# A change to a kernel

A Trainium2 kernel in raw Bass. Each change is traced through the code before it is run; then its result is given, and at the end why.

## The inputs

From the reference program:

~~~python
kernel_name = 'mk_macaron_d2_jaxref_r4_a1a2ec'
~~~

The reference program's inputs, by name, type and shape:

~~~text
L0_attn_x: float32 [8, 512, 256]
L0_attn_Wv: float32 [256, 256]
L0_attn_Wk: float32 [256, 256]
L0_attn_bk: float32 [256]
L0_attn_Wq: float32 [256, 256]
L0_attn_bq: float32 [256]
L0_attn_Wo: float32 [256, 256]
L0_ffn_w_gate: float32 [704, 256]
L0_ffn_w_up: float32 [704, 256]
L0_ffn_w_down: float32 [256, 704]
L1_attn_wq: float32 [256, 256]
L1_attn_aq: float32 [16, 256]
L1_attn_bq: float32 [256, 16]
L1_attn_wk: float32 [256, 256]
L1_attn_ak: float32 [16, 256]
L1_attn_bk: float32 [256, 16]
L1_attn_wv: float32 [256, 256]
L1_attn_av: float32 [16, 256]
L1_attn_bv: float32 [256, 16]
L1_attn_wo: float32 [256, 256]
L1_attn_ao: float32 [16, 256]
L1_attn_bo: float32 [256, 16]
L1_ffn_gamma_x: float32 [256]
L1_ffn_gamma_slot: float32 [256]
L1_ffn_slot_embeds: float32 [8, 128, 256]
L1_ffn_w1: float32 [256, 1024]
L1_ffn_w2: float32 [1024, 256]
~~~

## The kernel

This version passes the check below. Parts that the changes do not touch are left out, as marked.

~~~python
from contextlib import ExitStack
import numpy as np
import concourse.bass as bass
from concourse import mybir
B, T, D, P = 8, 512, 256, 128
NT = T // P
F, FC = 704, 6
FH = F // 2
NS, HID = 1024, 1024
NH, HD = 16, 16
# ... lines 11 to 17 stand in the diff
SLS, VA = 16.0, 16.0
C_ID, C_OUT, C_BF = 0, 128, 129
# ... lines 20 to 53 left out
def at_a1(b):
    return AT["a1", b]
A1_GROUPS = [(t, j0, GROUP[t]) for t in range(NT) for j0 in range(0, 4, GROUP[t])]
NG = len(A1_GROUPS)
# ... lines 58 to 68 stand in the diff
A0_GROUPS = (((0,), P), ((1,), P), ((3, 2), 0))
def a0_columns(kb):
    return {0: (0, 0, 0), 1: (1, 0, 4 * P), 3: (2, 0, 7 * P), 2: (2, P, 8 * P)}[kb] + ((NT - kb) * P,)
# ... lines 72 to 78 stand in the diff
W_N = {k: i + 1 for i, k in enumerate(W_GROUPS)}
W_L = {k: i + 1 for i, k in enumerate(k for k in W_GROUPS if k[0] != "lora")}
# ... lines 81 to 86 left out
def shape_constants():
# ... lines 88 to 97 left out
    for h in range(2):
        for side in range(2):
            rows = slice(64 * side, 64 * side + 64)
# ... lines 101 to 109 left out
    def wait_ge(self, name, value):
        if value <= 0:
            return
        if self.notes is not None:
            self.notes.append(("wait", name, value))
        elif self.seen.get(name, 0) < value:
            self.eng.wait_ge(self.sems[name], value)
            self.seen[name] = value
    def tick(self):
        self.own += 1
        return self.own
# ... lines 121 to 123 left out
    def take(self, key, choice):
        if self.q.notes is not None:
            self.q.notes.append(("take", key, choice))
        else:
            for i in self.spots[key]:
                if i in self.free:
                    self.q.wait_ge(*self.free[i])
    def after(self, key, name, value):
        if self.q.notes is not None:
            self.q.notes.append(("after", key, name, value))
        else:
            for i in self.spots[key]:
                self.free[i] = (name, value)
# ... lines 137 to 142 left out
    def then_inc(self, sem, by=1):
        self.notes[-1][3:5] = [self.names[id(sem)], by]
# ... lines 145 to 153 left out
    def matmul(self, out, l, r, start, stop):
        n = self.each(out, 4 if l.dtype == mybir.dt.float32 else 1)
        tiles = 2 if l.shape[0] <= P // 2 else 1
        return self.note(max(25, n / 2.4 + 2.5) / tiles, None, n * l.shape[0] / P)
    def transpose(self, out, src, ident):
        return self.note(109 * src.shape[0] / P, None, 2 * src.shape[0])
    def activation(self, out, src, func, scale=1.0, bias=0.0, accum_out=None):
        plain = func in (mybir.ActivationFunctionType.Copy, mybir.ActivationFunctionType.Identity, mybir.ActivationFunctionType.Abs,
                         mybir.ActivationFunctionType.Square)
        rows = sum(not isinstance(z, (int, float)) for z in (scale, bias))
        return self.note((155 if accum_out is None else 345) + 100 * rows + self.each(out, 0.87), None if plain else func)
    def far(self, *aps):
        return any(z.name == "psum" for z in aps)
    def tensor_copy(self, out, src):
        return self.vec(out, 0.53 if not self.far(out, src) else 1.04, not self.far(out, src))
    def tensor_tensor(self, out, l, r, op):
        return self.note(900, port=True) if op == mybir.AluOpType.pow else self.vec(out, port=not self.far(out, l, r))
    def tensor_scalar(self, out, src, *args):
        return self.note(150 + self.each(out, 3.75)) if self.kind == "pool" else self.vec(out, 0.55, not self.far(out, src))
    def scalar_tensor_tensor(self, out, l, c, r, *args):
        return self.vec(out, port=not self.far(out, l, r))
# ... lines 175 to 182 left out
    def memset(self, out, *args):
        return self.vec(out)
    def dma_start_transpose(self, out, src):
        return self.note(1290, None, 2.0 * out.shape[0] * self.each(out))
    def dma_start(self, out, src, **kw):
        return self.note(635, None, out.shape[0] * self.each(out) * (2 if out.dtype == mybir.dt.float16 else 4))
# ... lines 189 to 193 left out
        self.due, self.lead, self.needs, self.take, self.table = due, [], [], None, None
# ... lines 195 to 238 left out
    for _ in range(ROUNDS):
# ... lines 240 to 246 left out
    for _ in range(TRIES):
# ... lines 248 to 257 left out
    for i, (key, _, needs) in enumerate(done):
# ... lines 259 to 264 left out
    for i, (key, _, _) in enumerate(done):
# ... lines 266 to 347 left out
        _, _, i, n, piece = entry
# ... lines 349 to 409 left out
    for part in parts:
# ... lines 411 to 413 left out
def chain(stage, n):
    for i in range(n):
        yield from stage(i)
def bc(ap, n):
# ... lines 418 to 420 left out
def build(nc, a):
    f32, bf16, f16 = mybir.dt.float32, mybir.dt.bfloat16, mybir.dt.float16
    ALU, ACT, AX = mybir.AluOpType, mybir.ActivationFunctionType, mybir.AxisListType.X
    ctx = ExitStack()
    with ctx:
        def sb(name, shape, dt, st=ctx):
            return st.enter_context(nc.sbuf_tensor(name, shape, dt))
        s = {}
        for name in (
# ... lines 430 to 435 left out
                "a0_xn", "a0_xT", "a0_xh", "a0_xl", "a0_pj", "a0_sg", "a0_qh", "a0_ql", "a0_kh", "a0_kl",
# ... lines 437 to 444 stand in the diff
                "f1_si", "f1_ss", "f1_sl2", "f1_sx", "f1_ex", "f1_uh", "f1_ul", "f1_t0", "f1_t1", "f1_z", "f1_w1",
# ... lines 446 to 456 left out
        w1 = [sb(f"f1w1{n}", [P, 2, HID], f16) for n in "hl"]
# ... lines 458 to 464 left out
        s2 = sb("f1s2", [P, 2, 3, NT], f32)
# ... lines 466 to 468 left out
        mr1 = sb("f1mr", [P, P], bf16)
# ... lines 470 to 478 stand in the diff
        wd = [sb(f"wd{n}", [P, FC, D], f16, stA) for n in "hl"]
        f0 = {"xh": sb("f0xh", [P, 2, D], f32, stA), "Yx": sb("f0Yx", [P, 2 * D], f32, stA), "Mx": sb("f0Mx", [P, 2 * D], f32, stA),
# ... lines 481 to 487 stand in the diff
        bias0 = sb("a0b", [P, 2, 2], f32, stB)
        decay = sb("a0d", [P, C_END - C_MASK], f32, stB)
        gx = sb("gx", [P, D], f32, stB)
        a0 = {"kf": sb("a0kf", [P, 2, T], f32, stB), "qf": sb("a0qf", [P, 2, T], f32, stB), "af": sb("a0af", [P, 2, T], f32, stB)}
# ... lines 492 to 503 left out
        e1 = sb("f1e", [P, 2, 2, NT, 2 * P], f16, stD)
        eT = sb("f1eT", [P, 2, 2, 4, T], f16, stD)
        u = sb("f1u", [P, 2, 512], f32, stD)
        xn = sb("f1xn", [P, NT, D], f32, stD)
# ... lines 508 to 514 stand in the diff
        pr1 = sb("f1pr", [P, 2, 8, D], f16, stD)
        ctx.callback(stA.close)
        ctx.callback(stD.close)
# ... lines 518 to 526 left out
        psum = ctx.enter_context(nc.psum_tensor("psum", [P, 8, 512], f32))
# ... lines 528 to 532 left out
        def spot(key):
# ... lines 534 to 539 stand in the diff
            if key[0] in ("gate", "up"):
# ... lines 541 to 547 left out
            if key[0] == "down":
                m, part = divmod(key[1], 2)
# ... lines 550 to 562 left out
        def sync(e, q, banks):
            def load(b):
# ... lines 565 to 572 left out
            def weights():
                yield 0.0
                for nm in ("gate", "up"):
                    e.dma_start(raw[nm].rearrange("p (c d) -> p c d", d=D),
                                a["L0_ffn_w_" + nm][0:5 * P, :].rearrange("(c p) d -> p c d", p=P)).then_inc(s["w_dma" + nm[0]], 16)
                yield 0.2
                e.dma_start(cst[:, :], a["consts"][:, 0:C_ALL]).then_inc(s["w_dmac"], 16)
                for i, nm in enumerate(("gate", "up")):
                    e.dma_start(raw["tail"][:, i * D:(i + 1) * D], a["L0_ffn_w_" + nm][5 * P:F, :]).then_inc(s["w_dmat"], 16)
                e.dma_start(raw["down"].rearrange("p (m n) -> p m n", m=2),
                            a["L0_ffn_w_down"].rearrange("(m p) n -> p m n", p=P)).then_inc(s["w_dmad"], 16)
                yield 1.0
                e.dma_start(decay[:, :], a["consts"][:, C_MASK:C_END]).then_inc(s["w_dma2"], 16)
                for key in "qkvo":
                    e.dma_start(raw0[key].rearrange("p (k n) -> p k n", k=2),
                                a["L0_attn_W" + key].rearrange("(k p) n -> p k n", p=P)).then_inc(s["w_dma2"], 16)
                for i, nm in enumerate(("L0_attn_bq", "L0_attn_bk")):
                    e.dma_start(bias0[:, i, :], a[nm].rearrange("(k p) -> p k", p=P),
                                allow_slow_non_contiguous=True).then_inc(s["w_dma2"], 16)
                e.dma_start(gslot, a["L1_ffn_gamma_slot"].partition_broadcast(P)).then_inc(s["w_dma2"], 16)
                e.dma_start(gx[:, :], a["L1_ffn_gamma_x"].partition_broadcast(P)).then_inc(s["w_dma2"], 16)
                e.dma_start(g1[:, :], a["L1_ffn_gamma_x"].rearrange("(k p) -> p k", p=P),
                            allow_slow_non_contiguous=True).then_inc(s["w_dma2"], 16)
                e.dma_start(raw_w1.rearrange("p (k n) -> p k n", k=2),
                            a["L1_ffn_w1"].rearrange("(k p) n -> p k n", p=P)).then_inc(s["w_dma2"], 16)
                yield 45.0
                q.wait_ge("w_dma2", 176)
                q.wait_ge("w_T", W_N["down", 3])
                e.dma_start(raw_w2.rearrange("p (j d) -> p j d", d=D),
                            a["L1_ffn_w2"].rearrange("(j p) d -> p j d", p=P)).then_inc(s["w_dma2"], 16)
                e.dma_start(raw_se.rearrange("p (j d) -> p j d", d=D),
                            a["L1_ffn_slot_embeds"].rearrange("e t d -> (e t) d").rearrange("(j p) d -> p j d", p=P)).then_inc(s["w_dma2"], 16)
                yield 100.0
                q.wait_ge("w_T", W_N["se", 3])
                for n, key in enumerate("qkvo"):
                    e.dma_start(a1raw[:, n, :, :], a["L1_attn_w" + key].rearrange("(k p) d -> p k d", p=P)).then_inc(s["w_dma3"], 16)
                    e.dma_start(a1b[:, n, :, :], a["L1_attn_b" + key].rearrange("(k p) r -> p k r", p=P)).then_inc(s["w_dma3"], 16)
                    e.dma_start(a1low[:, n, 0:D], a["L1_attn_a" + key]).then_inc(s["w_dma3"], 16)
            def a1_moves(b):
                S = at_a1(b)
# ... lines 613 to 635 stand in the diff
                q.wait_ge("f1_nh", j + 1)
# ... lines 637 to 642 left out
            def f1_slots(j):
                S = at_f1(j)
                for jp in range(4):
# ... lines 646 to 653 stand in the diff
                for n in range(8):
                    t, hf = divmod(n, 2)
# ... lines 656 to 658 left out
                    e.dma_start_transpose(eT[:, hf, :, :, qrows(t)].rearrange("p m i s -> p (m i) s"),
                                          ub[:, hf, :, :].rearrange("p m n -> p (m n)")).then_inc(s[f"f1_t{hf}"], 16)
# ... lines 661 to 669 left out
            def f0_hidden(f):
                S = at_f0(f)
                for t in range(NT):
                    ft = 4 * f + t
                    yield S + 10.0 + 10.0 * t + 14.6
                    q.wait_ge("w_k", 4)
                    q.wait_ge("f0_hl", ft + 1)
                    q.wait_ge("f0_dn", ft - 1)
                    e.dma_start_transpose(f0["hT"][:, t % 2, :, :].rearrange("p m (c n) -> p (m c) n", c=FC),
                                          hhl[:, t % 2, :, :].rearrange("p m n -> p (m n)")).then_inc(s[f"f0_h{t % 2}"], 16)
# ... lines 680 to 686 stand in the diff
                banks.take(key, choice)
                return psum[:, spot(key), :]
# ... lines 689 to 692 left out
            def tr(out, src):
                n = src.shape[0]
                return e.transpose(out, src, ident[:n, :n])
            def weights():
# ... lines 697 to 765 left out
            def f0_gate(f):
                S = at_f0(f)
                for t in range(NT):
# ... lines 769 to 771 left out
                    for n in range(4):
                        yield G + 0.9 * n
                        up, hf = divmod(n, 2)
# ... lines 775 to 792 left out
            def f0_down(f):
                S = at_f0(f)
                for t in range(NT):
                    ft = 4 * f + t
                    G = S + 10.0 + 10.0 * t
                    hT = f0["hT"][:, t % 2, :, :]
                    for c in range(FC):
                        if c % 2 == 0:
                            yield G + 18.2 + 0.3 * c
# ... lines 802 to 808 stand in the diff
                    banks.after(("dn", ft), "f0_xu", ft + 1)
            def a0_front(b):
# ... lines 811 to 820 left out
                for g in range(4):
# ... lines 822 to 825 left out
                    W, cs = w0["qk"[i]], slice(c * P, (c + 1) * P)
# ... lines 827 to 831 left out
            def a0_values(b):
# ... lines 833 to 912 left out
            def head_rows(odd, n):
                return slice(64 * odd, 64 * odd + n)
            def masks(turned, out):
                for half in range(2):
                    for odd in range(2):
                        rows, o = head_rows(odd, 64), (2 * turned + half) * P
                        ins = e.matmul(out[odd][:, 64 * half:64 * half + 64], neg[rows, o:o + P], neg[rows, 4 * P:4 * P + 64],
                                       start=False, stop=half == 1)
                return ins
            def a1_first(b):
                S = at_a1(b)
                for c in range(2):
                    for g, (t, j0, n) in enumerate(A1_GROUPS):
# ... lines 926 to 929 left out
                        W = (t + 1) * P
                        key = ("s1", (2 * b + c) * NG + g)
                        banks.take(key, PAIRS[:1])
                        for i in range(n):
                            j = 4 * c + j0 + i
                            sc = [psum[:, spot(key) + odd, i * W:(i + 1) * W] for odd in range(2)]
                            for odd in range(2):
                                rows = head_rows(odd, 48)
# ... lines 938 to 970 stand in the diff
                for c in range(2):
# ... lines 972 to 981 stand in the diff
                            for odd in range(2):
# ... lines 983 to 989 stand in the diff
                            banks.after(("cv", 8 * b + 4 * c + t), "a1_c", 8 * b + 4 * c + t + 1)
            def a1_out(b):
                S = at_a1(b)
                cT = a1["cT"]
                for c in range(2):
                    for t in range(NT):
# ... lines 996 to 998 left out
                        q.wait_ge("a1_c", n + 1)
                        v = bank(("cT", n), ((2,), (3,)))[:, 0:P]
                        tr(v, a1["c"][:, t % 2, :]).then_inc(s["a1_cT"])
# ... lines 1002 to 1010 left out
            def f1_front(j):
                S = at_f1(j)
                for n in range(8):
                    t, hf = divmod(n, 2)
                    yield S + 12.5 + 2.0 * n
                    q.wait_ge("w_l", W_L["se", 3])
# ... lines 1017 to 1023 stand in the diff
                    ins.then_inc(s["f1_lg"])
                    banks.after(("lg", 8 * j + n), "f1_L", 8 * j + n + 1)
# ... lines 1026 to 1032 stand in the diff
                    ins.then_inc(s["f1_dT"])
# ... lines 1034 to 1040 stand in the diff
                S = at_f1(j)
                for jp in range(4):
                    yield S + 36.0 + 8.0 * jp
# ... lines 1044 to 1050 stand in the diff
                            ins = e.matmul(v[:, i * P:(i + 1) * P], idb[:, c:c + 1].broadcast_to([P, P]), mr1[:, :], start=part == 0, stop=part == 1)
                    ins.then_inc(s["f1_bc"])
                    banks.after(("bc", n), "f1_ds", n + 1)
            def f1_slots2(j):
                S = at_f1(j)
                for jp in range(4):
                    E = S + 36.0 + 8.0 * jp
                    n = 4 * j + jp
                    for i in range(2):
                        yield E + 5.6 + 2.5 * i
# ... lines 1061 to 1067 stand in the diff
                            ins = e.matmul(v[:, 0:D + 1], e1[:, jp % 2, 1, t, es], xn_h[:, t, 0:D + 1], start=False, stop=t == NT - 1)
                        ins.then_inc(s["f1_sl"])
                        banks.after(("sl", 2 * n + i), "f1_sl2", 2 * n + i + 1)
            def f1_mlp(j):
                S = at_f1(j)
                for c in range(4):
                    C = S + 50.0 + 20.0 * c
                    for hp in range(4):
                        n = 16 * j + 4 * c + hp
                        for i in range(2):
                            yield C + 1.6 * hp + 0.8 * i
                            if i == 0:
# ... lines 1080 to 1090 stand in the diff
                S = at_f1(j)
                for c in range(4):
                    C = S + 50.0 + 20.0 * c
                    for m in range(2):
                        ms_ = slice(m * P, (m + 1) * P)
                        for k in range(8):
                            if k % 2 == 0:
                                yield C + 11.0 + 2.8 * m + 0.35 * k
                            if m == 0 and k == 0:
                                q.wait_ge("f1_cb", 2 * j)
                                q.wait_ge("f1_w1", 16 * j + 4 * c + 4)
# ... lines 1102 to 1106 left out
            def f1_combine(j):
                S = at_f1(j)
                for tp in range(2):
# ... lines 1110 to 1120 left out
                            ins = three(v[:, i * D:(i + 1) * D], eT[:, k // 4, 0, k % 4, qs], eT[:, k // 4, 1, k % 4, qs], pr1[:, 0, k, :], pr1[:, 1, k, :], k == 0, k == 7)
                    ins.then_inc(s["f1_cb"])
# ... lines 1123 to 1129 stand in the diff
                st, mv, ve, rstd = ln[c]
                return e.activation(out, xb[:, b, t, :], ACT.Identity, bias=rstd[:, 1, t:t + 1], scale=rstd[:, 0, t:t + 1])
            def moments(c, b, name, away):
                st, _, ve, _ = ln[c]
# ... lines 1134 to 1137 left out
                e.activation(ve[:, 1, :], st[:, 0, 0:NT], ACT.Copy, scale=-1.0 / D).then_inc(s["act"])
                q.wait_ge("act", q.tick())
                for t in range(NT):
                    e.activation(away[:, t, :], xb[:, b, t, :], ACT.Square, bias=ve[:, 1, t:t + 1], accum_out=st[:, 1, t:t + 1]).then_inc(s[name + "_sq"])
            def f0_moments(f):
# ... lines 1143 to 1146 left out
            def a0_moments(b):
# ... lines 1148 to 1153 left out
            def weights():
                for i, (key, n) in enumerate(W_FOUR):
                    yield (5.0, 12.0, 19.0, 28.0)[i]
                    rows = slice(0, 64 if key == "tail" else P)
                    q.wait_ge("w_qy", i + 1)
                    e.activation(wq[key][1][rows, :], wq[key][0][rows, :], ACT.Abs, scale=MAGIC).then_inc(s["w_qr"])
# ... lines 1160 to 1273 left out
            def a1_front(b):
                S = at_a1(b)
                for tp in range(2):
# ... lines 1277 to 1284 left out
                    e.activation(a1["xT"][:, 0, :, 2 * tp * P:(2 * tp + 2) * P], psum[:, spot(("a1x", 2 * b + tp)), :].rearrange("p (k n) -> p k n", k=2),
                                 ACT.Copy).then_inc(s["a1_xh"])
                for i in range(4):
# ... lines 1288 to 1293 left out
                        q.wait_ge(f"a1_{'qk'[k]}0", 96 * (b + 1))
# ... lines 1295 to 1312 stand in the diff
                    for g, (t, j0, n) in enumerate(A1_GROUPS):
# ... lines 1314 to 1322 stand in the diff
                    for t in range(NT):
                        n = 8 * b + 4 * c + t
                        A = S + a1_done_at(c, t)
                        cv = psum[:, spot(("cv", n)), 0:8 * VN].rearrange("p (h n) -> p h n", h=8)
                        yield A + 1.2
                        q.wait_ge("a1_ri", n + 1)
                        q.wait_ge("a1_cT", n - 1)
                        e.activation(a1["c"][:, t % 2, :].rearrange("p (h d) -> p h d", d=HD), cv[:, :, HD + 1:VN], ACT.Copy).then_inc(s["a1_c0"])
                        yield A + 3.6
                        q.wait_ge("a1_cT", n + 1)
                        q.wait_ge("a1_o", 4 * (b - 1) + t + 1)
                        e.activation(a1["cT"][:, 0, c, qrows(t)], psum[:, spot(("cT", n)), 0:P], ACT.Copy).then_inc(s["a1_ch"])
            def f1_front(j):
                S = at_f1(j)
                for n in range(8):
                    t, hf = divmod(n, 2)
# ... lines 1339 to 1391 left out
            def f1_mlp(j):
                S = at_f1(j)
                for c in range(4):
                    C = S + 50.0 + 20.0 * c
                    for hp in range(4):
# ... lines 1397 to 1399 left out
                        q.wait_ge("f1_w1", n + 1)
# ... lines 1401 to 1406 left out
                        e.activation(hT1[:, c % 2, 0, 2 * hp:2 * hp + 2, :], g2, ACT.Copy).then_inc(s["f1_hh"])
                    yield C + 17.5
                    q.wait_ge("f1_w2", 4 * j + c + 1)
                    q.wait_ge("f1_cb", 2 * j)
# ... lines 1411 to 1417 stand in the diff
                yield 0.0
                e.memset(mr1[:, :], 0.0).then_inc(s["w_k"])
                yield 8.5
                q.wait_ge("w_dmac", 16)
                e.tensor_copy(idb[:, :], cst[:, C_ID:C_ID + P]).then_inc(s["w_k"])
                for i in range(2):
                    e.memset(hhl[:, i, :, F:FC * P], 0.0).then_inc(s["w_k"])
            def weight_scales():
                for i, (key, w) in enumerate(W_FOUR):
# ... lines 1427 to 1429 left out
                    y, _, sc, rc = (z[0:n, :] for z in wq[key])
# ... lines 1431 to 1604 left out
                    e.scalar_tensor_tensor(x, psum[:, spot(("dn", ft)), 0:D], 0.5 / (HS * WS), x, ALU.mult, ALU.add).then_inc(s["f0_xu"])
# ... lines 1606 to 1632 left out
            def a0_scores(b):
                S = at_a0(b)
                for g, (kbs, m) in enumerate(A0_GROUPS):
# ... lines 1636 to 1646 left out
                    e.tensor_tensor(a0["a"][:, 1, o:o + w], af, a0["a"][:, 0, o:o + w], ALU.subtract).then_inc(s["a0_al"])
# ... lines 1648 to 1654 left out
                        e.scalar_tensor_tensor(x, psum[:, spot(("a0o", 2 * b + tp)), i * D:(i + 1) * D], cst[:, C_OUT:C_OUT + 1], x, ALU.mult, ALU.add).then_inc(s["a0_xu"])
# ... lines 1656 to 1666 stand in the diff
                q.wait_ge("f1_xu", 4 * (b + 1))
                q.wait_ge("f0_xn", 8 * B)
                q.wait_ge("a1_xn", 4 * b)
                normalize("x", b, "ln_ve")
                for tp in range(2):
# ... lines 1672 to 1674 left out
                    e.tensor_tensor(a1["xT"][:, 1, :, ts], psum[:, spot(("a1x", 2 * b + tp)), :].rearrange("p (k n) -> p k n", k=2), a1["xT"][:, 0, :, ts],
                                    ALU.subtract).then_inc(s["a1_xl"])
                for i in range(4):
# ... lines 1678 to 1680 left out
                    e.scalar_tensor_tensor(a1["st"][:, i % 2, 1, :], psum[:, spot(("a1p", 4 * b + i)), :], (0.25, 1.0)[k] / WS,
                                           a1["st"][:, i % 2, 0, :], ALU.mult, ALU.subtract).then_inc(s["a1_sl"])
                for t in range(NT):
                    yield S + 18.0 + 1.2 * t
                    q.wait_ge("a1_vh", 4 * b + t + 1)
                    e.scalar_tensor_tensor(a1["V"][:, b % 2, t, :, HD + 1:VN], psum[:, spot(("a1v", 4 * b + t)), 0:D].rearrange("p (h d) -> p h d", d=HD),
                                           VA / WS, a1["V"][:, b % 2, t, :, 0:HD], ALU.mult, ALU.subtract).then_inc(s["a1_vl"])
            def a1_max(b):
                S = at_a1(b)
                for c in range(2):
                    nm = a1["nm"][:, c, :, :]
# ... lines 1692 to 1713 stand in the diff
                    for g, (t, j0, n) in enumerate(A1_GROUPS):
                        i = (2 * b + c) * NG + g
# ... lines 1716 to 1723 stand in the diff
                for c in range(2):
                    for t in range(NT):
                        n = 8 * b + 4 * c + t
                        A = S + a1_done_at(c, t)
                        cv = psum[:, spot(("cv", n)), 0:8 * VN].rearrange("p (h n) -> p h n", h=8)
# ... lines 1729 to 1731 left out
                        q.wait_ge("a1_av", (2 * b + c) * NG + a1_last_group(t) + 1)
                        e.reciprocal(ri, cv[:, :, HD]).then_inc(s["a1_ri"])
                        yield A + 1.7
                        q.wait_ge("a1_c0", n + 1)
                        e.tensor_tensor(cs, cv[:, :, 0:HD], c3, ALU.add).then_inc(s["a1_ca"])
                        q.wait_ge("a1_ca", n + 1)
                        e.tensor_tensor(c3, cs, bc(ri, HD), ALU.mult).then_inc(s["a1_c"])
# ... lines 1739 to 1800 left out
                    e.tensor_reduce(mn[:, 4 * hf:4 * hf + 4], psum[:, spot(("dT", 2 * j + hf)), :].rearrange("p (i s) -> p i s", i=4), AX, ALU.max).then_inc(s["f1_mn"])
# ... lines 1802 to 1823 left out
                    e.tensor_tensor(d3, Lg[:, :, jp * 256:(jp + 1) * 256], psum[:, spot(("bc", n)), 0:2 * P].unsqueeze(1).broadcast_to([P, NT, 2 * P]),
                                    ALU.subtract).then_inc(s["f1_ds"])
# ... lines 1826 to 1841 left out
                        e.scalar_tensor_tensor(sb16[:, 1, :, i, :], psum[:, spot(("sl", 2 * n + i)), 0:D].rearrange("p (k n) -> p k n", k=2), si[:, i:i + 1],
                                               sb16[:, 0, :, i, :], ALU.mult, ALU.subtract).then_inc(s["f1_sl2"])
# ... lines 1844 to 1875 left out
        def gpsimd(e, q, banks):
# ... lines 1877 to 1897 left out
            def weights():
                yield 0.0
                e.memset(pw[:, 0:4], -0.5).then_inc(s["w_pw"])
                e.memset(pw[:, 4:8], 0.5).then_inc(s["w_pw"])
                yield 44.5
                q.wait_ge("w_sq", 1)
                e.tensor_tensor(wst[:, 120:128], mn[:, :], wst[:, 112:120], ALU.pow).then_inc(s["w_pw"])
# ... lines 1905 to 1915 left out
            def f0_hidden(f):
                S = at_f0(f)
                for t in range(NT):
                    ft = 4 * f + t
                    G = S + 10.0 + 10.0 * t
                    yield G + 11.2
                    q.wait_ge("f0_hy", ft + 1)
# ... lines 1923 to 1925 left out
                    q.wait_ge("f0_hh", ft + 1)
                    hh = hhl[:, t % 2, :, 0:F]
                    e.tensor_tensor(hh[:, 1, :], f0["h"][:, ft % 3, :], hh[:, 0, :], ALU.subtract).then_inc(s["f0_hl"])
            def a1_probs(b):
                S = at_a1(b)
                for c in range(2):
                    for g, (t, j0, n) in enumerate(A1_GROUPS):
                        i = (2 * b + c) * NG + g
# ... lines 1934 to 1941 stand in the diff
            def f1_second(j):
                S = at_f1(j)
                for n in range(8):
                    hf = n % 2
                    yield S + f1_e2_at(n) + 1.6
                    q.wait_ge("f1_uh", 8 * j + n + 1)
                    e.tensor_tensor(ub[:, hf, 1, :], u[:, hf, :], ub[:, hf, 0, :], ALU.subtract).then_inc(s["f1_ul"])
            def f1_mlp(j):
                S = at_f1(j)
                for c in range(4):
                    for hp in range(4):
                        yield S + 50.0 + 20.0 * c + 1.6 * hp + 3.2
                        q.wait_ge("f1_hh", 16 * j + 4 * c + hp + 1)
                        e.tensor_tensor(hT1[:, c % 2, 1, 2 * hp:2 * hp + 2, :], gg[:, hp % 2, :, :], hT1[:, c % 2, 0, 2 * hp:2 * hp + 2, :],
                                        ALU.subtract).then_inc(s["f1_hl"])
# ... lines 1957 to 1963 left out
        def _(e):
            perform(sync, e, s, order["sp"], spots)
        @block.gpsimd
        def _(e):
# ... lines 1968 to 1991 left out
~~~

## The check

Each version is built for the chip and then run in the instruction-level simulator with its race detector on. The run must end, and the outputs must be finite and agree with the reference within bounds. A version can fail by a data race, a semaphore race, a deadlock, NaN or inf, wrong values, a read of memory that it has not written, or a refusal by the build. The simulator fills memory that was never written with NaN and refuses most reads of bytes that still belong to an earlier tile.

## Change 1, to the kernel above

~~~diff
--- before.py
+++ after.py
@@ -11,7 +11,6 @@
 VN = 2 * HD + 1
 GROUP = (4, 2, 1, 1)
 DECAY = 0.99
-MAXROW = 4096.0
 WS, XS, HS = 64.0, 64.0, 16.0
 QS, AS, VS = 1024.0, 16.0, 1024.0
 WVO = 512.0
@@ -58,11 +57,11 @@
 def f1_e2_at(n):
     return 36.0 + 8.0 * (n // 2) + (0.5, 4.0)[n % 2]
 def a1_s1_at(c, g):
-    return 22.0 + c * 20.0 + 1.8 * g
+    return a1_s2_at(c, g) - 3.0
 def a1_s2_at(c, g):
-    return 64.0 + c * 36.0 + 2.4 * g + 2.2 * A1_GROUPS[g][0]
+    return 26.0 + c * 36.0 + 2.4 * g + 2.2 * A1_GROUPS[g][0]
 def a1_av_at(c, g):
-    return a1_s2_at(c, g) + 5.0
+    return a1_s2_at(c, g) + 8.0
 PAIRS = ((0, 1), (2, 3), (4, 5), (6, 7))
 ANY = tuple((i,) for i in (7, 6, 5, 4, 3, 2, 1, 0))
 LONG = ANY[:6]
@@ -72,7 +71,7 @@
 def a1_last_group(t):
     return max(g for g in range(NG) if A1_GROUPS[g][0] == t)
 def a1_done_at(c, t):
-    return a1_s2_at(c, a1_last_group(t)) + 6.0
+    return a1_s2_at(c, a1_last_group(t)) + 9.0
 W_GROUPS = ([("gate", i) for i in range(3)] + [("up", i) for i in range(3)] + [("tail", i) for i in range(2)] +
             [("down", i) for i in range(4)] + [("se", i) for i in range(4)] +
             [x for n in range(4) for x in (("lora", n), ("a1w", n))])
@@ -437,8 +436,8 @@
                 "a0_v", "a0_a", "a0_vh", "a0_vl", "a0_af", "a0_ah",
                 "a0_al", "a0_o", "a0_xu",
                 "a1_xn", "a1_xT", "a1_xh", "a1_xl", "a1_pj", "a1_sh", "a1_sl", "a1_q0", "a1_q1", "a1_k0", "a1_k1",
-                "a1_on", "a1_v", "a1_vh", "a1_vl", "a1_s1", "a1_m", "a1_mt", "a1_mT", "a1_mr", "a1_m0", "a1_m1",
-                "a1_s2", "a1_ex", "a1_ph", "a1_pl", "a1_av", "a1_ri", "a1_c0", "a1_ca", "a1_c", "a1_cT", "a1_ch",
+                "a1_on", "a1_v", "a1_vh", "a1_vl", "a1_s1", "a1_m",
+                "a1_ex", "a1_pT", "a1_ph", "a1_pl", "a1_av", "a1_ri", "a1_c0", "a1_ca", "a1_c", "a1_cT", "a1_ch",
                 "a1_cl", "a1_o", "a1_xu",
                 "f1_ve", "f1_rs", "f1_u", "f1_x", "f1_nh", "f1_nl", "f1_lg", "f1_L", "f1_ms",
                 "f1_cm", "f1_dT", "f1_mn", "f1_mt", "f1_mT", "f1_mr", "f1_bc", "f1_ds", "f1_dx", "f1_eh", "f1_el", "f1_sl",
@@ -470,9 +469,8 @@
         stA, stB, stC, stD = ExitStack(), ExitStack(), ExitStack(), ExitStack()
         a1 = {"xh": sb("a1xh", [P, 2, D], f32, stC), "xT": sb("a1xT", [P, 2, 2, T], f16, stC), "st": sb("a1st", [P, 2, 2, T], f16, stC),
               "Q": sb("a1Q", [P, 8, T], f16, stC), "K": sb("a1K", [P, 8, T], f16, stC), "V": sb("a1V", [P, 2, NT, NH, VN], f16, stC),
-              "PT": sb("a1PT", [P, 2, 2, T], f32, stC), "pr": sb("a1pr", [P, 2, 2, 2, T], f16, stC),
+              "pb": sb("a1pb", [P, 2, 6 * T], f16, stC), "pT": sb("a1pT", [P, 2, 16, P], f16, stC),
               "nm": sb("a1nm", [P, 2, 8, NT], f32, stC),
-              "mh": sb("a1mh", [P, 8, NT], f16, stC), "mt": sb("a1mt", [P, 2, 2, 4 * NT], f32, stC), "mr": sb("a1mr", [64, 2, P], f16, stC),
               "ri": sb("a1ri", [P, 2, 8], f32, stC), "c": sb("a1c", [P, 2, P], f32, stC), "cT": sb("a1cT", [P, 2, 2, T], f16, stC)}
         stC.close()
         wgu = [sb(f"wgu{n}", [P, 2, 2 * F], f16, stA) for n in "hl"]
@@ -481,7 +479,7 @@
               "scx": sb("f0scx", [P, 2, 2 * D // 16], f32, stA), "xT": sb("f0xT", [P, 2, 2, 2, 2, P], f16, stA),
               "h": sb("f0h", [P, 3, F], f32, stA), "Y": sb("f0Y", [P, 2, FC * P], f32, stA), "M": sb("f0M", [P, 2, FC * P], f32, stA),
               "sc": sb("f0sc", [P, 2, 2, F // 16], f32, stA), "hT": sb("f0hT", [P, 2, 2, FC * P], f16, stA),
-              "gap": sb("f0gap", [P, 704], f32, stA)}
+              "gap": sb("f0gap", [P, 704 + 672], f32, stA)}
         xhl = f0["Mx"][:, :].bitcast(f16).rearrange("p (m i d) -> p m i d", m=2, i=2)
         hhl = f0["M"][:, :, :].rearrange("p i n -> p (i n)").bitcast(f16).rearrange("p (i m n) -> p i m n", i=2, m=2)
         w0 = {n: [sb(f"a0w{n}{m}", [P, 2, D], f16, stB) for m in "hl"] for n in ("q", "k", "vo")}
@@ -508,7 +506,7 @@
         ub = xn[:, :, :].rearrange("p t d -> p (t d)").bitcast(f16).rearrange("p (i m n) -> p i m n", i=2, m=2)
         dd = sb("f1d", [P, NS], f32, stD)
         Lg = sb("f1L", [P, NT, NS], f32, stD)
-        sl = sb("f1sl", [P, 4, 2, 2, 2 * P], f16, stD)
+        sl = sb("f1sl", [P, 3, 2, 2, 2 * P], f16, stD)
         sb16 = sb("f1ss", [P, 2, 2, 2, P], f16, stD)
         gg = sb("f1g", [P, 2, 2, 2 * P], f32, stD)
         hT1 = sb("f1hT", [P, 2, 2, 8, 2 * P], f16, stD)
@@ -534,6 +532,9 @@
             return spots[key][0] if key in spots else 0
         def pair(key):
             return slice(spot(key), spot(key) + 2)
+        def probs(i, w):
+            v = a1["pb"][:, i % 2, :]
+            return v[:, 0:2 * w], v[:, 2 * w:4 * w], v[:, 2 * w:6 * w].bitcast(f32), v[:, 0:4 * w]
         def qrows(t):
             return slice(t * P, (t + 1) * P)
         def halves(key, src):
@@ -613,23 +614,24 @@
                 for i in range(4):
                     c, k = divmod(i, 2)
                     yield S + 12.5 + 1.6 * i
-                    q.wait_ge("a1_on", 5)
                     q.wait_ge("a1_sl", 4 * b + i + 1)
-                    q.wait_ge("a1_s2", (2 * (b - 1) + c + 1) * NG)
+                    q.wait_ge("a1_s1", (2 * (b - 1) + c + 1) * NG)
                     dst, kinds = ((a1["Q"], (0, 1, 0)), (a1["K"], (0, 0, 1)))[k]
                     for odd in range(2):
                         for part, kind in enumerate(kinds):
                             o = 64 * odd + 16 * part
                             e.dma_start(dst[o:o + 16, 4 * c:4 * c + 4, :],
                                         a1["st"][64 * odd:64 * odd + 64, i % 2, kind, :]).then_inc(s[f"a1_{'qk'[k]}{c}"], 16)
+            def a1_probs(b):
+                S = at_a1(b)
                 for c in range(2):
-                    yield S + 45.6 + 20.0 * c
-                    q.wait_ge("a1_mr", 2 * b + c + 1)
-                    for odd in range(2):
-                        for part in range(2):
-                            r_, o = 16 * (2 * odd + part), 64 * odd + 48 + part
-                            e.dma_start(a1["Q"][o:o + 1, 4 * c:4 * c + 4, :],
-                                        a1["mr"][r_:r_ + 16, c, :]).then_inc(s[f"a1_m{c}"], 16)
+                    for g, (t, j0, n) in enumerate(A1_GROUPS):
+                        i = (2 * b + c) * NG + g
+                        yield S + a1_s2_at(c, g) + 5.0
+                        w = n * (t + 1) * P
+                        q.wait_ge("a1_pl", i + 1)
+                        q.wait_ge("a1_av", i - 1)
+                        e.dma_start_transpose(a1["pT"][:, i % 2, 0:4 * w // P, :], probs(i, w)[3]).then_inc(s["a1_pT"], 16)
             def f1_rows(j):
                 S = at_f1(j)
                 yield S + 8.0
@@ -646,8 +648,8 @@
                     n = 4 * j + jp
                     yield S + 36.0 + 8.0 * jp + 11.5
                     q.wait_ge("f1_sl2", 2 * n + 2)
-                    q.wait_ge("f1_w1", 16 * (j - 1) + 4 * jp + 4)
-                    e.dma_start_transpose(sl[:, jp, :, :, :].rearrange("p m k (i n) -> p (m k i) n", i=2),
+                    q.wait_ge("f1_w1", 4 * (n - 2))
+                    e.dma_start_transpose(sl[:, n % 3, :, :, :].rearrange("p m k (i n) -> p (m k i) n", i=2),
                                           sb16[:, :, :, :, :].rearrange("p m k i n -> p (m k i n)")).then_inc(s["f1_sx"], 16)
             def f1_second(j):
                 S = at_f1(j)
@@ -680,7 +682,7 @@
             def last():
                 yield 1.0e6
                 q.wait_ge("out", 16 * B)
-            return [weights(), *[chain(z, B) for z in (load, a1_moves, store)],
+            return [weights(), *[chain(z, B) for z in (load, a1_moves, a1_probs, store)],
                     *[chain(z, 2 * B) for z in (f0_tokens, f0_hidden, f1_rows, f1_slots, f1_second)], last()]
         def tensor(e, q, banks):
             def bank(key, choice):
@@ -802,7 +804,7 @@
                         if c == 0:
                             q.wait_ge("w_k", 8)
                             q.wait_ge(f"f0_h{t % 2}", 16 * (ft // 2 + 1))
-                            v = bank(("dn", ft), ((2,), (3,), (4,), (5,), (6,), (7,)))[:, 0:D]
+                            v = bank(("dn", ft), ((2,),))[:, 0:D]
                         cs = slice(c * P, (c + 1) * P)
                         ins = three(v, hT[:, 0, cs], hT[:, 1, cs], wd[0][:, c, :], wd[1][:, c, :], c == 0, c == FC - 1)
                     ins.then_inc(s["f0_dn"])
@@ -938,33 +940,6 @@
                                 e.matmul(sc[odd], a1["Q"][rows, j, qrows(t)], a1["K"][rows, j, 0:W], start=True, stop=False)
                             ins = masks(0, [z[:, t * P:W] for z in sc])
                         ins.then_inc(s["a1_s1"])
-                        banks.after(key, "a1_m", (2 * b + c) * NG + g + 1)
-            def a1_maxima(b):
-                S = at_a1(b)
-                for c in range(2):
-                    yield S + 44.2 + 20.0 * c
-                    q.wait_ge("a1_mt", 2 * b + c + 1)
-                    v = bank(("mT", 2 * b + c), ((2,), (3,)))
-                    tr(v[0:64, 0:P], a1["mt"][:, :, :, :].rearrange("p o q n -> p (o q n)")).then_inc(s["a1_mT"])
-                    banks.after(("mT", 2 * b + c), "a1_mr", 2 * b + c + 1)
-            def a1_second(b):
-                S = at_a1(b)
-                for c in range(2):
-                    for g, (t, j0, n) in enumerate(A1_GROUPS):
-                        yield S + a1_s2_at(c, g)
-                        q.wait_ge(f"a1_m{c}", 64 * (b + 1))
-                        W = (t + 1) * P
-                        key = ("s2", (2 * b + c) * NG + g)
-                        banks.take(key, PAIRS[:1])
-                        for i in range(n):
-                            j = 4 * c + j0 + i
-                            for kb in range(t + 1):
-                                sc = [psum[:, spot(key) + odd, i * W + kb * P:i * W + (kb + 1) * P] for odd in range(2)]
-                                for odd in range(2):
-                                    rows = head_rows(odd, 50)
-                                    ins = e.matmul(sc[odd], a1["K"][rows, j, qrows(kb)], a1["Q"][rows, j, qrows(t)], start=True, stop=kb < t)
-                            ins = masks(1, sc)
-                        ins.then_inc(s["a1_s2"])
                         banks.after(key, "a1_ex", (2 * b + c) * NG + g + 1)
             def a1_values(b):
                 S = at_a1(b)
@@ -972,10 +947,10 @@
                     for g, (t, j0, n) in enumerate(A1_GROUPS):
                         yield S + a1_av_at(c, g)
                         q.wait_ge("a1_vl", 4 * b + 4)
-                        q.wait_ge("a1_on", 5)
-                        q.wait_ge("a1_pl", (2 * b + c) * NG + g + 1)
+                        q.wait_ge("a1_on", 1)
+                        q.wait_ge("a1_pT", 16 * ((2 * b + c) * NG + g + 1))
                         if j0 == 0:
-                            cv = bank(("cv", 8 * b + 4 * c + t), ((3,), (2,)))[:, 0:8 * VN].rearrange("p (h n) -> p h n", h=8)
+                            cv = bank(("cv", 8 * b + 4 * c + t), ((3,), (2,), (4,), (5,), (6,), (7,)))[:, 0:8 * VN].rearrange("p (h n) -> p h n", h=8)
                         W = (t + 1) * P
                         slot = ((2 * b + c) * NG + g) % 2
                         for i in range(n):
@@ -983,7 +958,7 @@
                                 h = 2 * (j0 + i) + odd
                                 for kb in range(t + 1):
                                     for m in range(2):
-                                        ins = e.matmul(cv[:, h, :], a1["pr"][:, slot, m, odd, i * W + kb * P:i * W + (kb + 1) * P],
+                                        ins = e.matmul(cv[:, h, :], a1["pT"][:, slot, (2 * m + odd) * n * (t + 1) + i * (t + 1) + kb, :],
                                                        a1["V"][:, b % 2, kb, 8 * c + h, :], start=kb == 0 and m == 0, stop=kb == t and m == 1)
                         ins.then_inc(s["a1_av"])
                         if g == a1_last_group(t):
@@ -1017,7 +992,7 @@
                     q.wait_ge("f1_ds", 4 * j)
                     q.wait_ge("f1_ex", 8 * j)
                     ns = slice(hf * 512, (hf + 1) * 512)
-                    v = bank(("lg", 8 * j + n), ((4,), (5,), (6,), (7,), (2,), (3,)) if j < 13 else ANY)
+                    v = bank(("lg", 8 * j + n), ANY[:4] if j < 13 else ANY)
                     q.wait_ge("f1_x", 80 * (j + 1))
                     for k in range(2):
                         ins = three(v, f1xT[:, 0, t, k, :], f1xT[:, 1, t, k, :], se[0][:, k, ns], se[1][:, k, ns], k == 0, k == 1)
@@ -1026,7 +1001,7 @@
                 for hf in range(2):
                     yield S + 30.0 + 1.0 * hf
                     q.wait_ge("f1_cm", j + 1)
-                    v = bank(("dT", 2 * j + hf), ((4,), (5,), (6,), (7,), (2,), (3,)) if j < 13 else ANY)
+                    v = bank(("dT", 2 * j + hf), ANY[:4] if j < 13 else ANY)
                     for i in range(4):
                         c = (4 * hf + i) * P
                         ins = tr(v[:, i * P:(i + 1) * P], dd[:, c:c + P])
@@ -1034,7 +1009,7 @@
                     banks.after(("dT", 2 * j + hf), "f1_mn", 2 * j + hf + 1)
                 yield S + 34.5
                 q.wait_ge("f1_mt", j + 1)
-                v = bank(("fm", j), ((4,), (5,), (6,), (7,), (2,), (3,)) if j < 13 else ANY)
+                v = bank(("fm", j), ANY[:4] if j < 13 else ANY)
                 tr(v[0:16, 0:P], mt1[:, :, :].rearrange("p a n -> p (a n)")).then_inc(s["f1_mT"])
                 banks.after(("fm", j), "f1_mr", j + 1)
             def f1_slots(j):
@@ -1044,7 +1019,7 @@
                     q.wait_ge("w_k", 2)
                     q.wait_ge("f1_mr", j + 1)
                     n = 4 * j + jp
-                    v = bank(("bc", n), ((4,), (5,), (6,), (7,), (2,), (3,)) if j < 13 else ANY)
+                    v = bank(("bc", n), ANY[:4] if j < 13 else ANY)
                     for i in range(2):
                         for part in range(2):
                             c = 8 * part + 2 * jp + i
@@ -1061,7 +1036,7 @@
                         q.wait_ge("f1_nl", j + 1)
                         q.wait_ge("f1_el", n + 1)
                         es = slice(i * P, (i + 1) * P)
-                        v = bank(("sl", 2 * n + i), ((4,), (5,), (6,), (7,), (2,), (3,)) if j < 13 else ANY)
+                        v = bank(("sl", 2 * n + i), ANY[:4] if j < 13 else ANY)
                         for t in range(NT):
                             e.matmul(v[:, 0:D + 1], e1[:, jp % 2, 0, t, es], xn_h[:, t, 0:D + 1], start=t == 0, stop=False)
                             e.matmul(v[:, 0:D], e1[:, jp % 2, 0, t, es], xn_l[:, t, :], start=False, stop=False)
@@ -1080,11 +1055,11 @@
                                 q.wait_ge("w_sl", W_SPLIT["w2"])
                                 q.wait_ge("f1_sx", 16 * (4 * j + c + 1))
                                 q.wait_ge("f1_cb", 2 * j)
-                                v = bank(("w1", n), ((4,), (5,), (6,), (7,), (2,), (3,)) if j < 13 else ANY)
+                                v = bank(("w1", n), ANY[:4] if j < 13 else ANY)
                             hs = slice((2 * hp + i) * P, (2 * hp + i + 1) * P)
                             for k in range(2):
                                 ins = three(v[:, i * 256:(i + 1) * 256], w1[0][:, k, hs], w1[1][:, k, hs],
-                                            sl[:, c, 0, k, :], sl[:, c, 1, k, :], k == 0, k == 1)
+                                            sl[:, (4 * j + c) % 3, 0, k, :], sl[:, (4 * j + c) % 3, 1, k, :], k == 0, k == 1)
                         ins.then_inc(s["f1_w1"])
                         banks.after(("w1", n), "f1_g", n + 1)
             def f1_mlp2(j):
@@ -1123,7 +1098,7 @@
                     banks.after(("cb", 2 * j + tp), "f1_xu", 4 * j + 2 * tp + 2)
             return [weights(), retention_weights(),
                   *[chain(z, 2 * B) for z in (f0_gate, f0_down)],
-                  *[chain(z, B) for z in (a0_front, a0_values, a0_scores, a0_out, a1_front, a1_first, a1_maxima, a1_second, a1_values, a1_out)],
+                  *[chain(z, B) for z in (a0_front, a0_values, a0_scores, a0_out, a1_front, a1_first, a1_values, a1_out)],
                   *[chain(z, 2 * B) for z in (f1_front, f1_slots, f1_slots2, f1_mlp, f1_mlp2, f1_combine)]]
         def scalar(e, q, banks):
             def scaled(c, b, out, t):
@@ -1295,18 +1270,11 @@
                     e.activation(a1["st"][:, i % 2, 0, :], psum[:, spot(("a1p", 4 * b + i)), :], ACT.Copy, scale=(0.25, 1.0)[k] / WS).then_inc(s["a1_sh"])
                 for t in range(NT):
                     yield S + 17.2 + 1.2 * t
-                    q.wait_ge("a1_on", 5)
+                    q.wait_ge("a1_on", 1)
                     q.wait_ge("a1_v", 4 * b + t + 1)
                     q.wait_ge("a1_av", 2 * NG * (b - 1))
                     e.activation(a1["V"][:, b % 2, t, :, 0:HD], psum[:, spot(("a1v", 4 * b + t)), 0:D].rearrange("p (h d) -> p h d", d=HD), ACT.Copy,
                                  scale=VA / WS).then_inc(s["a1_vh"])
-            def a1_maxima(b):
-                S = at_a1(b)
-                for c in range(2):
-                    yield S + 44.9 + 20.0 * c
-                    q.wait_ge("a1_mT", 2 * b + c + 1)
-                    q.wait_ge(f"a1_m{c}", 64 * b)
-                    e.activation(a1["mr"][:, c, :], psum[0:64, spot(("mT", 2 * b + c)), 0:P], ACT.Copy).then_inc(s["a1_mr"])
             def a1_probs(b):
                 S = at_a1(b)
                 for c in range(2):
@@ -1314,9 +1282,14 @@
                         i = (2 * b + c) * NG + g
                         yield S + a1_s2_at(c, g) + 1.0
                         w = n * (t + 1) * P
-                        q.wait_ge("a1_s2", i + 1)
-                        q.wait_ge("a1_pl", i - 1)
-                        e.activation(a1["PT"][:, i % 2, :, 0:w], psum[:, pair(("s2", i)), 0:w], ACT.Exp).then_inc(s["a1_ex"])
+                        q.wait_ge("a1_m", i + 1)
+                        q.wait_ge("a1_pT", 16 * (i - 1))
+                        x, W = probs(i, w)[2], (t + 1) * P
+                        for odd in range(2):
+                            for k in range(n):
+                                ins = e.activation(x[:, odd * w + k * W:odd * w + (k + 1) * W], psum[:, spot(("s1", i)) + odd, k * W:(k + 1) * W], ACT.Exp,
+                                                   bias=a1["nm"][:, c, 4 * odd + j0 + k, t:t + 1])
+                        ins.then_inc(s["a1_ex"])
             def a1_ctx(b):
                 S = at_a1(b)
                 for c in range(2):
@@ -1411,7 +1384,7 @@
                     e.activation(pr1[:, 0, 2 * c:2 * c + 2, :], psum[:, spot(("w2", 4 * j + c)), :].rearrange("p (m d) -> p m d", m=2), ACT.Copy).then_inc(s["f1_ph"])
             return [weights(), weight_halves(), retention_weights(), straight(),
                   *[chain(z, 2 * B) for z in (f0_tokens, f0_hidden, f0_halves)],
-                  *[chain(z, B) for z in (f0_moments, a0_moments, a0_front, a0_qk, a0_values, a0_scores, a1_front, a1_maxima, a1_probs, a1_ctx)],
+                  *[chain(z, B) for z in (f0_moments, a0_moments, a0_front, a0_qk, a0_values, a0_scores, a1_front, a1_probs, a1_ctx)],
                   *[chain(z, 2 * B) for z in (f1_front, f1_rows, f1_weights, f1_slots, f1_second, f1_mlp)]]
         def vector(e, q, banks):
             def weights():
@@ -1656,11 +1629,7 @@
             def a1_constants():
                 yield at_a1(0) - 5.0
                 q.wait_ge("f0_xu", 2 * B * NT)
-                e.memset(a1["K"][32:64, :, :], MAXROW).then_inc(s["a1_on"])
-                e.memset(a1["K"][96:128, :, :], MAXROW).then_inc(s["a1_on"])
                 e.memset(a1["V"][:, :, :, :, HD:HD + 1].rearrange("p i t h n -> p (i t h) n"), 1.0).then_inc(s["a1_on"])
-                e.memset(a1["Q"][32:64, :, :], 0.0).then_inc(s["a1_on"])
-                e.memset(a1["Q"][96:128, :, :], 0.0).then_inc(s["a1_on"])
             def a1_front(b):
                 S = at_a1(b)
                 yield S
@@ -1692,22 +1661,11 @@
                     for g, (t, j0, n) in enumerate(A1_GROUPS):
                         yield S + a1_s1_at(c, g) + 1.0
                         q.wait_ge("a1_s1", (2 * b + c) * NG + g + 1)
+                        q.wait_ge("a1_ex", (2 * (b - 1) + c) * NG + g + 1)
                         w = (t + 1) * P
                         out = nm[:, :, t].rearrange("p (o j) -> p o j", o=2)[:, :, j0:j0 + n]
                         src = psum[:, pair(("s1", (2 * b + c) * NG + g)), 0:n * w].rearrange("p o (i k) -> p o i k", i=n)
                         e.tensor_reduce(out, src, AX, ALU.max, negate=True).then_inc(s["a1_m"])
-                    yield S + 43.0 + 20.0 * c
-                    q.wait_ge("a1_m", (2 * b + c + 1) * NG)
-                    mh, mt = a1["mh"], a1["mt"]
-                    e.tensor_scalar(mh[:, :, :], nm, 1.0 / MAXROW, None, ALU.mult).then_inc(s["dve"])
-                    q.wait_ge("dve", q.tick())
-                    q.wait_ge("a1_mT", 2 * b + c)
-                    m2 = mh[:, :, :].rearrange("p (o j) t -> p o (j t)", o=2)
-                    e.tensor_copy(mt[:, :, 0, :], m2).then_inc(s["dve"])
-                    k = q.tick()
-                    q.wait_ge("dve", k)
-                    e.scalar_tensor_tensor(mt[:, :, 1, :], nm.rearrange("p (o j) t -> p o (j t)", o=2), 1.0 / MAXROW, m2,
-                                           ALU.mult, ALU.subtract).then_inc(s["a1_mt"])
             def a1_probs(b):
                 S = at_a1(b)
                 for c in range(2):
@@ -1716,8 +1674,8 @@
                         yield S + a1_s2_at(c, g) + 1.9
                         w = n * (t + 1) * P
                         q.wait_ge("a1_ex", i + 1)
-                        q.wait_ge("a1_av", i - 1)
-                        e.tensor_copy(a1["pr"][:, i % 2, 0, :, 0:w], a1["PT"][:, i % 2, :, 0:w]).then_inc(s["a1_ph"])
+                        hi, _, x, _ = probs(i, w)
+                        e.tensor_copy(hi, x).then_inc(s["a1_ph"])
             def a1_ctx(b):
                 S = at_a1(b)
                 cT = a1["cT"]
@@ -1934,8 +1892,8 @@
                         yield S + a1_s2_at(c, g) + 2.8
                         w = n * (t + 1) * P
                         q.wait_ge("a1_ph", i + 1)
-                        e.tensor_tensor(a1["pr"][:, i % 2, 1, :, 0:w], a1["PT"][:, i % 2, :, 0:w], a1["pr"][:, i % 2, 0, :, 0:w],
-                                        ALU.subtract).then_inc(s["a1_pl"])
+                        hi, lo, x, _ = probs(i, w)
+                        e.tensor_tensor(lo, x, hi, ALU.subtract).then_inc(s["a1_pl"])
             def f1_powers(j):
                 yield at_f1(j) + 2.0
                 powers("p", "f1_ve", "f1_rs", j + 1, True)
~~~

### Trace

1. The hunks, in order.
- `MAXROW` goes. The schedule offsets `a1_s1_at`, `a1_s2_at`, `a1_av_at` and `a1_done_at` move.
- Semaphores `a1_mt`, `a1_mT`, `a1_mr`, `a1_m0`, `a1_m1`, `a1_s2` go; `a1_pT` arrives as a single name.
- Buffers `PT`, `pr`, `mh`, `mt`, `mr` go; `pb` and `pT` arrive. `gap` grows by 672 floats and `sl` drops from 4 slots to 3. A `probs` helper is added.
- SP: Q/K moves lose the `a1_on` wait and wait on `a1_s1`; the max-row DMAs go; a new `a1_probs` issues DMA transposes; `f1_slots` uses `n % 3`.
- TensorE: `a1_maxima` and `a1_second` go; `s1` is freed by `a1_ex`; values read `pT`; PSUM bank choices change.
- ScalarE: exp reads `s1` with bias `nm`. VectorE: memsets go, a wait on `a1_ex` comes in, the copy targets `hi`. Pool: `lo = x - hi`.

2. Space under the aliasing. `stC.close()` precedes the `stA` allocations, so `a1` lies over `stA`. The new `a1` in bytes: 2048 + 4096 + 4096 + 8192 + 8192 + 8448 + 12288 + 8192 + 256 + 64 + 1024 + 4096 = 60992. `stA`: `wgu` 11264, `wd` 6144, `xh`, `Yx`, `Mx` 6144, `scx` 256, `xT` 4096, `h` 8448, `Y` 6144, `M` 6144, `sc` 704, `hT` 6144, `gap` 5504, also 60992. So `a1` ends exactly at the end of `stA`. `stA` grows by 2688 bytes and `stD` shrinks by 2048; the overall total cannot be formed from the printed lines.

3. Are unwritten rows of Q or K now read? The memsets of rows 32:64 and 96:128 are gone. The remaining matmul uses `head_rows(odd, 48)`, rows 0..47 and 64..111. The DMAs use `o = 64 * odd + 16 * part` for three parts, which covers exactly those rows. Rows 48 and 49 were read only by the removed `head_rows(odd, 50)`.

4. Do the Q moves now overrun f0 data in the same bytes? They wait on `a1_sl`, from VectorE's `a1_front`, which first waits `f0_xn` at 8 * B and `f1_xu`. `a1_constants`, due 5.0 earlier on the same queue, waits `f0_xu` at 2 * B * NT. The f0 matmuls precede `f0_xu`, so the moves are likely ordered behind them. The waits on `a1_on` drop from 5 to 1, which matches the single memset left.

5. Layout of `probs`. The width w is 512 for t = 0, 1, 3 and 384 for t = 2. `hi` is f16 0..2w, `lo` is 2w..4w, and `x` is 2w..6w viewed as f32, so 6w is at most 3072, the slot length. Exp writes `odd * w + k * W` for k < n and fills all 2w floats. The transpose takes 4w/128 blocks: 16, or 12 for t = 2. The block of (m, odd, i, kb) starts at column m*2w + odd*w + i*W + kb*P, which is index `(2 * m + odd) * n * (t + 1) + i * (t + 1) + kb`, as the reader has it.

6. Does `lo` destroy `x` before it is read? On Pool, element k of `lo` falls inside float k//2 of `x`, never ahead of the element being read. An ascending stream reads it first. The Trainium skill's warning about overlapping operands concerns VectorE's two-port modes; this instruction runs on Pool, and VectorE's `tensor_copy(hi, x)` has no overlap.

7. Is the exp bias right? The reduce writes -max into `nm` at o*4 + j0 + k for t, and the bias reads `4 * odd + j0 + k`, `t:t + 1`. The `s1` output has queries on partitions, so a [P, 1] bias fits, and the transpose puts keys on partitions for the `V` matmul. `nm` is rewritten only after `a1_ex` of the previous batch's same group. Bank `s1` is released by `a1_ex`, which follows `a1_m`.

8. `sl` with three slots: the transpose for n overwrites slot n % 3, last read by group n-3, whose `f1_w1` count ends at 4*(n-2). The wait is `4 * (n - 2)`. For n = 3 that is 4, exactly group 0. The reader uses `(4 * j + c) % 3`, the same slot.

9. Can two increments of `a1_pT` be in flight at once? The lines:
- SP, group i: `q.wait_ge("a1_pl", i + 1)`, `q.wait_ge("a1_av", i - 1)`, then the transpose with +16 on `a1_pT`.
- TensorE, group i: `q.wait_ge("a1_pT", 16 * (i + 1))`.
- ScalarE, group i: `q.wait_ge("a1_pT", 16 * (i - 1))`.

Run i = 0: SP waits `a1_pl` at 1; `a1_av` at -1 is skipped. Transpose 0 starts. Run i = 1: exp 1 has no `a1_pT` wait, since 16 * 0 is skipped, and uses the other `pb` slot. Copy 1 and subtract 1 follow, `a1_pl` reaches 2, and SP's `a1_av` wait is at 0, skipped. Transpose 1 may therefore be issued while transpose 0 is still running.

TensorE then waits `a1_pT` at 16 for group 0. Increments from transpose 0 and from transpose 1 both feed that count.

10. Does some other chain hold transpose 1 back? At a middle trip, i = 10: SP waits `a1_av` at 9, so values 8 are done, and values 8 waited for 16 * 9, meaning transposes 0..8. `a1_pl` at 11 depends on exp 10, which waited 16 * 9 as well. Neither mentions transpose 9. At the last trip, i = 127, the waits are `a1_av` at 126 and 16 * 126, so transpose 126 is again free to be in flight. By these waits, adjacent pairs can overlap.

11. Does issue from one SP queue order them? The Trainium skill, on DMA, says completion is not FIFO per issuing engine. It also says that two DMAs in flight sharing one semaphore let a wait pass before the earlier one has landed, and calls for one semaphore per in-flight slot. With 15 of transpose 0's increments and 1 of transpose 1's, TensorE's wait at 16 passes while part of `pT` slot 0 is not landed. ScalarE's wait for exp 2 at 16 fails likewise: it could overwrite `pb` slot 0 under transpose 0.

The printed neighbours with two transpose slots in flight carry one name per slot: `s[f"f0_h{t % 2}"]` and `s[f"f1_t{hf}"]`. `a1_pT` does not.

12. Remaining places. The Q/K moves now wait `a1_s1` for the last reader of the previous batch, which is the only reader left. All printed DMA transposes come from SP, so they form one stream. The `bank` choices only narrow or widen lists, and `banks.take` still waits.

13. Weighing. Layout, space and values close. The open fault is `a1_pT`: adjacent transposes in flight share one counter, and both the waits at `16 * (i + 1)` and `16 * (i - 1)` can be met by different increments. It stands from the first pair of groups of batch 0. Any data overlap on `pT` or `pb` would only follow from it. The forecast is a semaphore race; the remaining chance of a pass is that the detector treats transposes on one queue as completing in order.

Verdict before the run: it fails with a semaphore race (chance of passing: 17 in 100).

### Result

The version failed with a semaphore race.

~~~text
SemaphoreRace: SP (I-528) increments semaphore 195:s_a1_pT from 16 to 32 and is not ordered after PE (I-21512)'s wait for it >= 16, which can be met by SP (I-526) (incremented it to 16) and also by this update: on hardware the wait may pass after either.
~~~

## Trying a fix

Step 9 found this fault: PE's wait for `a1_pT` >= 16 is group 0's; I-526 is transpose 0, and I-528, raising 16 to 32, is transpose 1. Step 10's last trip should be 175, since `NG` is 11. ScalarE's wait has the same slip; each slot needs its own semaphore.

~~~diff
--- before.py
+++ after.py
@@ -438,5 +438,5 @@
                 "a1_xn", "a1_xT", "a1_xh", "a1_xl", "a1_pj", "a1_sh", "a1_sl", "a1_q0", "a1_q1", "a1_k0", "a1_k1",
                 "a1_on", "a1_v", "a1_vh", "a1_vl", "a1_s1", "a1_m",
-                "a1_ex", "a1_pT", "a1_ph", "a1_pl", "a1_av", "a1_ri", "a1_c0", "a1_ca", "a1_c", "a1_cT", "a1_ch",
+                "a1_ex", "a1_pT0", "a1_pT1", "a1_ph", "a1_pl", "a1_av", "a1_ri", "a1_c0", "a1_ca", "a1_c", "a1_cT", "a1_ch",
                 "a1_cl", "a1_o", "a1_xu",
                 "f1_ve", "f1_rs", "f1_u", "f1_x", "f1_nh", "f1_nl", "f1_lg", "f1_L", "f1_ms",
@@ -632,5 +632,5 @@
                         q.wait_ge("a1_pl", i + 1)
                         q.wait_ge("a1_av", i - 1)
-                        e.dma_start_transpose(a1["pT"][:, i % 2, 0:4 * w // P, :], probs(i, w)[3]).then_inc(s["a1_pT"], 16)
+                        e.dma_start_transpose(a1["pT"][:, i % 2, 0:4 * w // P, :], probs(i, w)[3]).then_inc(s[f"a1_pT{i % 2}"], 16)
             def f1_rows(j):
                 S = at_f1(j)
@@ -949,5 +949,6 @@
                         q.wait_ge("a1_vl", 4 * b + 4)
                         q.wait_ge("a1_on", 1)
-                        q.wait_ge("a1_pT", 16 * ((2 * b + c) * NG + g + 1))
+                        trip, slot = divmod((2 * b + c) * NG + g, 2)
+                        q.wait_ge(f"a1_pT{slot}", 16 * (trip + 1))
                         if j0 == 0:
                             cv = bank(("cv", 8 * b + 4 * c + t), ((3,), (2,), (4,), (5,), (6,), (7,)))[:, 0:8 * VN].rearrange("p (h n) -> p h n", h=8)
@@ -1284,5 +1285,5 @@
                         w = n * (t + 1) * P
                         q.wait_ge("a1_m", i + 1)
-                        q.wait_ge("a1_pT", 16 * (i - 1))
+                        q.wait_ge(f"a1_pT{i % 2}", 16 * (i // 2))
                         x, W = probs(i, w)[2], (t + 1) * P
                         for odd in range(2):
~~~

Group i now counts to `16 * (i // 2 + 1)` on its slot's semaphore. Group i + 2's transpose follows `a1_av` at i + 1, hence TensorE's wait for group i, and follows `a1_pl` at i + 3, hence ScalarE's wait. No uncounted increment is loose. The patch adds one semaphore to a list the change had shortened by five. The remaining risk is a second fault behind this one, in the left-out lines or the new aliasing. Chance of passing: 80 in 100.

The patched version passed the check.

The run confirms that one semaphore per slot meets the race detector; the patched version was not run on a chip. The patch cures the fault: `16 * (trip + 1)` and `16 * (i // 2)` count just the transposes of their own slot. It gives up neither the overlap of neighbouring transposes nor any part of the change, and costs one more semaphore name. The printed lines show no other place to mend.

## Why change 1 failed

The deciding rule is in the Trainium skill's DMA page: completion is not FIFO per issuing engine, and when two DMAs in flight share one semaphore, a wait for the first one's count can pass before it has landed; the page calls for one semaphore per in-flight slot. Before the change no DMA stood here: TensorE waited on `a1_pl`, raised once per group by Pool's own subtract.

A chip could be harmed too (not run): TensorE could read `pT` before it has fully landed, and exp 2 could overwrite `pb` under transpose 0.

The trace in hindsight. The forecast was right, and steps 9 and 11 decided it.

Step 10 is false where it says "At the last trip, i = 127, the waits are `a1_av` at 126 and 16 * 126". `GROUP = (4, 2, 1, 1)` gives NG = 1 + 2 + 4 + 4 = 11, so there are 2 * 8 * 11 = 176 groups. At the last, i = 175, the waits are `a1_av` at 174 and 16 * 174, and transpose 174 is the free one. The argument survives.

Step 12 is inexact where it says that the `bank` choices "only narrow or widen lists": `ANY[:4]` also reverses the order of banks 4 to 7. The forecast does not rest on it.

The result settles the doubt in step 13 about transposes on one queue: the checker does not take their increments of one semaphore as landing in order. The patched version passed with the new layout, the three `sl` slots and the bank choices as the change left them.

To carry over. When several DMAs raise one semaphore, run the first trips and take each wait with each increment that it does not count. Ask whether that increment is ordered after the wait, or after the increments that the wait counts. If it is ordered after neither, the wait can pass on the wrong increment: order the two, or give each slot in flight its own semaphore.
